# A change to a kernel

A Trainium2 kernel in raw Bass for eight cores. Each change is traced through the code before it is run; then its result is given, and at the end why.

## The inputs

The reference program's inputs, by name, type and shape, before any split over the cores:

~~~text
x: float32 [32, 64, 256]
ctx_2048: float32 [32, 64, 256]
L0_xattn_gamma: float32 [64]
L0_xattn_beta: float32 [64]
L0_xattn_Wq: float32 [512, 64]
L0_xattn_bq: float32 [512]
L0_xattn_Wkv: float32 [1024, 64]
L0_xattn_bkv: float32 [1024]
L0_xattn_Wo: float32 [64, 512]
L0_xattn_bo: float32 [64]
L1_xattn_ln1_w: float32 [256]
L1_xattn_ln1_b: float32 [256]
L1_xattn_ln2_w: float32 [256]
L1_xattn_ln2_b: float32 [256]
L1_xattn_maa_x: float32 [256]
L1_xattn_maa_w: float32 [256]
L1_xattn_maa_k: float32 [256]
L1_xattn_maa_v: float32 [256]
L1_xattn_maa_r: float32 [256]
L1_xattn_maa_g: float32 [256]
L1_xattn_maa_w1: float32 [256, 160]
L1_xattn_maa_w2: float32 [5, 32, 256]
L1_xattn_time_decay: float32 [256]
L1_xattn_decay_w1: float32 [256, 64]
L1_xattn_decay_w2: float32 [64, 256]
L1_xattn_faaaa: float32 [32, 8, 1]
L1_xattn_Wr: float32 [256, 256]
L1_xattn_Wk: float32 [256, 256]
L1_xattn_Wv: float32 [256, 256]
L1_xattn_Wg: float32 [256, 256]
L1_xattn_Wo: float32 [256, 256]
L1_xattn_gn_w: float32 [256]
L1_xattn_gn_b: float32 [256]
L1_xattn_fmaa_k: float32 [256]
L1_xattn_fmaa_r: float32 [256]
L1_xattn_fWk: float32 [256, 256]
L1_xattn_fWr: float32 [256, 256]
L1_xattn_fWv: float32 [256, 256]
~~~

## The kernel

This version passes the check below. Parts that the changes do not touch are left out, as marked.

~~~python
import numpy as np
import concourse.bass as bass
from concourse import mybir
from concourse.alu_op_type import AluOpType as ALU
from contextlib import ExitStack
from typing import Callable, NamedTuple
FP32 = mybir.dt.float32
FR = mybir.dt.float32r
BF16 = mybir.dt.bfloat16
ACT = mybir.ActivationFunctionType
CORES = 8
B_ALL, L, C = 32, 64, 256
B = B_ALL // CORES
P = 128
PAIRS = B // 2
CC = 64
HP = 4
H = 2 * HP
QT = C // P
UNITS = B * HP
T = B * L
TT = T // P
CT = C // P
HS = 8
MAA = 5
MD = 32
DD = 64
EPS = 1e-5
VECTORS = ["ln1_w", "ln1_b", "ln2_w", "ln2_b", "maa_x", "maa_w", "maa_k", "maa_v", "maa_r", "maa_g",
           "time_decay", "faaaa", "gn_w", "gn_b", "fmaa_k", "fmaa_r"]
SQUARES = ["Wr", "Wk", "Wv", "Wg", "Wo", "fWk", "fWr", "fWv"]
# ... lines 32 to 38 stand in the diff
    at, out = 0, {}
    for name, width in fields:
        out[name] = (at, width)
# ... lines 42 to 46 left out
def build(nc, dram):
    with ExitStack() as es:
        def sb(name, shape, dtype=FP32):
# ... lines 50 to 52 left out
        shared = Shared(nc, es, sb, sem)
        first = attention(nc, sb, sem, shared, dram)
        second = rwkv(nc, sb, sem, shared, dram)
# ... lines 56 to 82 left out
class Shared:
    def __init__(self, nc, es, sb, sem):
        self.psum = es.enter_context(nc.psum_tensor("psum", [P, 8 * 512], FP32))
        self.banks = [self.psum[:, b * 512:(b + 1) * 512] for b in range(8)]
        self.params = sb("params_sb", [P, WIDTH])
        self.X = sb("X", [P, PAIRS, C])
        self.ident = sb("ident", [P, P])
        self.eps = sb("eps", [P, 1])
# ... lines 91 to 93 left out
        self.norm1 = Norm(sb, sem, "time")
# ... lines 95 to 101 left out
        self.low_input = sem("low_input")
        self.low_product = sem("low_product")
    def par(self, name, *dims):
        at, width = OFF[name]
        v = self.params[:, at:at + width]
        return v.rearrange("p (a b) -> p a b", a=dims[0]) if dims else v
    def keep_clock(self, nc, bank, n):
        for _ in range(n):
            nc.tensor.matmul(bank[:, :], self.idle[:, 0:P], self.idle[:, :], start=True, stop=True)
class Norm:
    def __init__(self, sb, sem, name):
# ... lines 113 to 116 left out
        self.xa = sb("xa_" + name, [P, CT, B, L + 1])
# ... lines 118 to 123 left out
        self.turned = sem("turned_" + name)
        self.affine_done = sem("affine_done_" + name)
        self.state_in = sem("state_in_" + name)
        self.diff_done = sem("diff_done_" + name)
    def moments(self, nc, dve, X, j):
        nc.vector.bn_stats(self.stat[:, j, :], X[:, j, :]).then_inc(self.stats_done, 1)
        dve.wait_ge(self.stats_done, j + 1)
        nc.vector.bn_aggr(self.mom[:, j, :], self.stat[:, j, :]).then_inc(self.moments_done, 1)
    def inverse_std(self, nc, act, eps, j):
        act.wait_ge(self.moments_done, j + 1)
        nc.scalar.activation(self.rstd[:, j:j + 1], self.mom[:, j, 1:2], ACT.Ln, bias=eps[:, 0:1])\
            .then_inc(self.log_done, 1)
        act.wait_ge(self.log_done, j + 1)
        nc.scalar.activation(self.rstd[:, j:j + 1], self.rstd[:, j:j + 1], ACT.Exp, scale=-0.5)\
            .then_inc(self.rstd_done, 1)
    def normalise(self, nc, dve, X, j):
        dve.wait_ge(self.rstd_done, j + 1)
        nc.vector.tensor_scalar(self.xh[:, j, :], X[:, j, :], self.mom[:, j, 0:1], self.rstd[:, j:j + 1],
                                ALU.subtract, ALU.mult).then_inc(self.normalised, 1)
    def turn(self, nc, pe, banks, ident, tokens):
        for j in tokens:
            pe.wait_ge(self.normalised, j + 1)
            for c in range(CT):
                ins = nc.tensor.transpose(banks[c][:, j * P:(j + 1) * P], self.xh[:, j, c * P:(c + 1) * P],
                                          ident[:, :])
                if j == tokens[-1]:
                    ins.then_inc(self.turned, 1)
    def tokens_before(self, c, tokens):
        return by_sample(self.sx[:, c, :])[:, tokens, :], self.xa[:, c, tokens, 0:L], self.xa[:, c, tokens, 1:L + 1]
    def affine(self, nc, act, banks, weight, bias, samples, done=0):
        for c in range(CT):
            act.wait_ge(self.turned, done + c + 1)
            nc.scalar.activation(self.xa[:, c, samples, 1:L + 1], by_sample(banks[c][:, 0:T])[:, samples, :],
# ... lines 157 to 163 stand in the diff
def by_sample(t):
    return t.rearrange("p (b l) -> p b l", l=L)
PAIR_SAMPLES = [slice(0, 2), slice(2, 4)]
def low_inputs(nc, dve, shared, pair):
    N1 = shared.norm1
    samples, done = PAIR_SAMPLES[pair], CT * pair
    for c in range(CT):
        N1.diff(nc, dve, c, samples, done)
    for c in range(CT):
        dve.wait_ge(N1.diff_done, done + c + 1)
        difference, _, token = N1.tokens_before(c, samples)
        nc.vector.scalar_tensor_tensor(by_sample(shared.xx[:, c, :])[:, samples, :], difference,
                                       shared.par("maa_x")[:, c:c + 1], token, ALU.mult, ALU.add)\
            .then_inc(shared.low_input, 1)
def low_products(nc, pe, shared, pair, low_banks):
    maa_w1 = shared.par("maa_w1", CT)
    for bank, cols in zip(low_banks, (slice(0, P), slice(P, P + MD))):
        for ci in range(CT):
            pe.wait_ge(shared.low_input, CT * pair + ci + 1)
            ins = nc.tensor.matmul(bank, maa_w1[:, ci, cols], shared.xx[:, ci, pair * P:(pair + 1) * P],
                                   start=ci == 0, stop=ci == CT - 1)
        ins.then_inc(shared.low_product, 1)
def attention(nc, sb, sem, shared, dram):
    banks, X, ident, norm1 = shared.banks, shared.X, shared.ident, shared.norm1
# ... lines 188 to 195 left out
    HALF = [slice(0, CC), slice(CC, P)]
# ... lines 197 to 219 left out
    turned = banks[4:6]
# ... lines 221 to 229 left out
    def both_scores(g):
        first = shared.psum[:, 4 * (g % 2) * C:4 * (g % 2 + 1) * C]
# ... lines 232 to 266 left out
    probs_ready = sem("probs_ready")
# ... lines 268 to 289 left out
        for half in range(2):
# ... lines 291 to 299 left out
    def gpsimd(pool):
        pool.wait_ge(loaded0[2], 16)
        nc.gpsimd.tensor_copy(ident[:, :], par0("ident")).then_inc(ident_copied, 1)
        def normalise(g, h):
            s = g % 2
            pool.wait_ge(recip_ready, 2 * g + h + 1)
            for q in range(QT):
                n = 2 * h + q
                row = probs[:, g % PROBS, h, q, :]
                nc.gpsimd.tensor_scalar(row, row, recip[:, s, n:n + 1], 1.0, ALU.mult, ALU.mult)\
                    .then_inc(norm_ready, 1)
        for g in range(UNITS):
# ... lines 312 to 327 left out
            if g > UNITS // 2 and g % 2:
                per_unit = HS // (UNITS // 4)
                first = (g - UNITS // 2) // 2 * per_unit
# ... lines 331 to 333 left out
    def vector(dve):
# ... lines 335 to 372 left out
        def invert_sums(g, h):
            s, cols = g % 2, slice(2 * h, 2 * h + 2)
            dve.wait_ge(probs_ready, 4 * g + 2 * h + 2)
            nc.vector.reciprocal(recip[:, s, cols], sums[:, s, cols]).then_inc(recip_ready, 1)
        def take(kind, n):
            bank = product_banks(kind, n)
# ... lines 379 to 383 left out
            elif kind == "ln":
                dve.wait_ge(norm1.turned, CT)
                nc.vector.tensor_scalar(norm1.xa[:, 1, PAIR_SAMPLES[0], 1:L + 1], by_sample(bank[1][:, 0:P]),
                                        shared.par("ln1_w")[:, 1:2], shared.par("ln1_b")[:, 1:2], ALU.mult, ALU.add)\
                    .then_inc(norm1.affine_done, 1)
            else:
                dve.wait_ge(z_full, n + 1)
                nc.vector.tensor_copy(z[:, n, 1, :, :], by_head(bank[1])).then_inc(z_by_dve, 1)
        def take_pT(g):
# ... lines 393 to 395 left out
            nc.vector.tensor_copy(row_half(g, 1), blocks(turned[1])).then_inc(pT_by_dve, 1)
        def add_residual(m, part):
            i, s = divmod(m, 2)
            rows = HALF[s]
            if part == 0:
                dve.wait_ge(attended, HP * (m + 1))
                nc.vector.scalar_tensor_tensor(X[rows, i, :], acc[s][0:CC], out_bias[rows, 0:1], X[rows, i, :],
                                               ALU.add, ALU.add).then_inc(first_added, 1)
            else:
                dve.wait_ge(first_added, m + 1)
                nc.vector.tensor_tensor(X[rows, i, :], acc[s][CC:P], X[rows, i, :], ALU.add)\
                    .then_inc(residual_added, 1)
# ... lines 408 to 413 left out
        nc.vector.tensor_tensor(out_bias[:, :], par0("bo"), bias_out, ALU.add).then_inc(out_bias_ready, 1)
# ... lines 415 to 421 left out
        for g in range(UNITS):
# ... lines 423 to 425 left out
            if g in IN_SLOT:
                take(*IN_SLOT[g])
# ... lines 428 to 449 stand in the diff
            act.dma_start(p0[:, cols], dram["params0_dram"][:, cols]).then_inc(loaded0[part], 16)
        act.preload_act_table_set("natural_log_exp_and_others")
        act.wait_ge(eps_set, 1)
        act.wait_ge(gn_vars, 1)
        nc.scalar.activation(rstd[:, :], block_var, ACT.Ln, bias=shared.eps[:, 0:1]).then_inc(gn_log, 1)
        act.wait_ge(gn_log, 1)
        nc.scalar.activation(rstd[:, :], rstd[:, :], ACT.Exp, scale=-0.5).then_inc(gn_rstd, 1)
        act.wait_ge(qk_folded, 1)
        nc.scalar.activation(wqk[:, :, 0, :], qk_fold[0], ACT.Copy, scale=SCALE).then_inc(wqk_by_act, 1)
        act.wait_ge(qq_bias_ready, 2)
        def exps(g, h):
# ... lines 461 to 464 left out
            for q in range(QT):
                n = 2 * h + q
                nc.scalar.activation(probs[:, g % PROBS, h, q, :], scores(g, h)[:, q * C:(q + 1) * C], ACT.Exp,
                                     bias=neg_max[:, s, n:n + 1], accum_out=sums[:, s, n:n + 1])\
                    .then_inc(probs_ready, 1)
        def take(kind, n):
            bank = product_banks(kind, n)
# ... lines 472 to 476 left out
            elif kind == "ln":
                act.wait_ge(norm1.turned, CT)
                nc.scalar.activation(norm1.xa[:, 0, PAIR_SAMPLES[0], 1:L + 1], by_sample(bank[0][:, 0:P]),
                                     ACT.Identity, scale=shared.par("ln1_w")[:, 0:1],
                                     bias=shared.par("ln1_b")[:, 0:1]).then_inc(norm1.affine_done, 1)
            else:
                act.wait_ge(z_full, n + 1)
                nc.scalar.copy(z[:, n, 0, :, :], by_head(bank[0])).then_inc(z_by_act, 1)
        def take_pT(g):
# ... lines 486 to 488 left out
            nc.scalar.copy(row_half(g, 0), blocks(turned[0])).then_inc(pT_by_act, 1)
# ... lines 490 to 500 left out
        for g in range(UNITS):
# ... lines 502 to 504 left out
            if 0 < g < UNITS - 1:
                exps(g + 1, 0)
            if g in IN_SLOT:
                take(*IN_SLOT[g])
            if 0 < g < UNITS - 1:
# ... lines 510 to 517 stand in the diff
        pe.wait_ge(loaded0[0], 16)
        pe.wait_ge(stats_done, 2 * PAIRS)
        nc.tensor.matmul(block_mean, block, moments[:, :, 0], start=True, stop=True).then_inc(gn_means, 1)
        shared.keep_clock(nc, turned[1], 2)
        pe.wait_ge(loaded0[1], 16)
        for v in range(HP):
            for h, copy in HALF_PAIRS:
                ins = nc.tensor.matmul(qk_fold[h][HALF[copy], v, :], wq[HALF[h], v, :], wk[HALF[h], v, :],
                                       start=True, stop=True)
        ins.then_inc(qk_folded, 1)
        pe.wait_ge(gn_offsets, 3)
        nc.tensor.matmul(block_var, block, spread[:, :], start=True, stop=True).then_inc(gn_vars, 1)
        for v in range(HP):
            for rows in HALF:
                ins = nc.tensor.matmul(bias_fold[rows, v, :], wk[:, v, :], bq[:, v, :], start=True, stop=True)
        ins.then_inc(bias_folded, 1)
        shared.keep_clock(nc, turned[1], 6)
        def wait_taken(kind, n):
            if kind == "ln":
                pe.wait_ge(norm1.affine_done, CT)
# ... lines 538 to 540 left out
        def product(kind, n):
            bank = product_banks(kind, n)
            if kind == "qq":
# ... lines 544 to 548 left out
                for s in range(2):
                    ins = nc.tensor.matmul(bank[s][:, 0:C], wqk[HALF[s], v, :, :], xn[HALF[s], p, :],
                                           start=True, stop=True)
                ins.then_inc(qq_full, 1)
            elif kind == "ln":
                norm1.turn(nc, pe, bank, ident, [0])
            else:
# ... lines 556 to 558 left out
                for k in range(QT):
                    ins = nc.tensor.matmul(bank[k][:, :], cd[HALF[k], n, k * P:(k + 1) * P], wz[HALF[k], :, :, :],
                                           start=True, stop=True)
                ins.then_inc(z_full, 1)
        def score(g):
# ... lines 564 to 574 left out
            for q in range(QT):
                for h in range(2):
                    ins = nc.tensor.matmul(scores(g, h)[:, q * C:(q + 1) * C],
# ... lines 578 to 580 left out
        def turn(g):
            if g == 0:
                pe.wait_ge(ident_copied, 1)
                wait_taken("z", 0)
            else:
                pe.wait_ge(pT_by_act, g)
                pe.wait_ge(pT_by_dve, g)
            if g in IN_SLOT:
                wait_taken(*IN_SLOT[g])
            for h in range(2):
                pe.wait_ge(norm_ready, 4 * g + 2 * h + 2)
                for k in range(QT):
                    for q in range(QT):
                        for r, rows in enumerate(HALF):
                            ins = nc.tensor.transpose(blocks(turned[r])[:, (h * QT + k) * QT + q, :],
                                                      probs[rows, g % PROBS, h, q, k * P:(k + 1) * P],
                                                      ident[rows, rows])
            ins.then_inc(turned_ready, 1)
        def attend(g):
            m, v = divmod(g, HP)
            if g == 0:
                pe.wait_ge(qq_by_dve, HP)
            if v == 0:
                pe.wait_ge(z_by_act, m + 1)
                pe.wait_ge(z_by_dve, m + 1)
                if m > 1:
                    pe.wait_ge(residual_added, m - 1)
            pe.wait_ge(pT_by_act, g + 1)
            pe.wait_ge(pT_by_dve, g + 1)
            for k in range(QT):
                for h in range(2):
                    ins = nc.tensor.matmul(acc[m % 2][HALF[h]], z[:, m, k, 2 * v + h, :], pT[:, g % 2, h, k, :],
                                           start=v == 0 and k == 0, stop=v == HP - 1 and k == QT - 1,
                                           skip_group_check=True)
            ins.then_inc(attended, 1)
# ... lines 616 to 626 left out
        for v in range(HP):
            for h, copy in HALF_PAIRS:
                ins = nc.tensor.matmul(z_fold[h][HALF[copy], v, :], wv[HALF[h], v, :], wo[HALF[h], v, :],
                                       start=True, stop=True)
        ins.then_inc(z_folded, 1)
        score(1)
        pe.wait_ge(probs_ready, 4)
# ... lines 634 to 640 left out
        for g in range(UNITS):
            m, v = divmod(g, HP)
            if g + 2 < UNITS:
                score(g + 2)
            if g in IN_SLOT:
# ... lines 646 to 671 stand in the diff
    low1 = sb("low1", [P, T])
    low2 = sb("low2", [MD, T])
    xj = [sb(f"xj{j}", [P, CT, T]) for j in range(MAA)]
    dh = sb("dh", [DD, T])
    we = sb("we", [P, CT, T])
    r, k, v1, g, uk, own, yd, sq, rstd = (
        sb(n, [P, CT, T]) for n in ("r", "k", "v1", "g", "uk", "own", "yd", "sq", "group_rstd"))
    vhi, vlo = (sb(n, [P, CT, T], FR) for n in ("vhi", "vlo"))
# ... lines 680 to 682 left out
    s = sb("s", [P, RING, T])
    rs = sb("rs", [P, RING, T])
    spread_copy = sb("spread_copy", [P, 2, T])
# ... lines 686 to 692 stand in the diff
             "rs_by_pool", "rs_by_dve", "rs_summed", "squared", "group_var", "group_log", "group_rstd",
             "scaled", "gated", "output_product", "residual_added", "affine_by_dve",
             "key_input", "receptance_input", "key_product",
             "key_relu", "key_squared", "receptance_product", "receptance_tanh", "value_product", "value_gated",
             "output_ready", "stored"]
# ... lines 698 to 710 stand in the diff
    v_banks = [bank[2], bank[3]]
    var_bank = [banks[5][:, 0:T], banks[5][:, T:2 * T]]
    output_bank = [bank[2], bank[3]]
    key_bank, receptance_bank = [bank[4], bank[5]], [bank[0], bank[1]]
# ... lines 715 to 721 stand in the diff
    KV_BY_POOL = (3, 6, 9, 12)
    SPREADS = [0, 1, 3, 2, 4, 6, 5, 7, 9, 8, 10, 12, 11, 13, 14, 15]
    def spread_bank(n):
        return v_banks[SPREADS.index(n) % VRING]
    def kv_before(n):
        return sum(1 for m in range(n + 1) if m not in KV_BY_POOL)
    def wait_spread_taken(engine, n):
        if n in KV_BY_POOL:
            engine.wait_ge(S["spread_copied"], KV_BY_POOL.index(n) + 1)
        else:
            engine.wait_ge(S["kv_by_dve"], kv_before(n))
    def count(step, group):
        return sum(1 for n in range(step + 1) if (n in RS_BY_DVE) == group)
# ... lines 735 to 744 stand in the diff
        for b in range(TT):
            sp.wait_ge(S["output_ready"], sum(1 for piece in VALUES if piece[0] <= b))
# ... lines 747 to 756 stand in the diff
            pool.wait_ge(S["spread_copied"], at + 1)
            pool.wait_ge(S["k_taken"], c + 1)
            nc.gpsimd.tensor_tensor(a[:, n, :, 1:L], by_sample(spread_copy[:, at % 2, :])[:, :, 0:L - 1],
                                    by_sample(k[:, c, :])[:, :, 0:L - 1], ALU.mult).then_inc(S["kv_by_pool"], 1)
        for n, (c, t) in enumerate(STEPS):
# ... lines 762 to 770 left out
            nc.gpsimd.tensor_tensor(rs[:, n % RING, :], r[:, c, :], s[:, n % RING, :], ALU.mult)\
                .then_inc(S["rs_by_pool"], 1)
    def vector(dve):
        def mixed(dst, N, weight, c, done, samples):
            nc.vector.scalar_tensor_tensor(by_sample(dst[:, c, :])[:, samples, :],
                                           by_sample(N.sx[:, c, :])[:, samples, :],
# ... lines 777 to 810 stand in the diff
                .then_inc(S["v_low"], 1)
        def ruk(c):
            dve.wait_ge(S["r_taken"], c + 1)
            nc.vector.scalar_tensor_tensor(uk[:, c, :], k[:, c, :], vec["faaaa"][:, c:c + 1], r[:, c, :],
                                           ALU.mult, ALU.mult).then_inc(S["ruk_ready"], 1)
        def own_part(c):
            dve.wait_ge(S["ruk_summed"], c + 1)
            dve.wait_ge(S["v_taken"], c + 1)
            nc.vector.tensor_tensor(own[:, c, :], ruk_bank[c], v1[:, c, :], ALU.mult).then_inc(S["own_ready"], 1)
# ... lines 820 to 823 left out
        def place_decay(c):
            dve.wait_ge(S["decay_ready"], c + 1)
            dve.wait_ge(S["v_taken"], 1)
            nc.vector.tensor_copy(decay_in_psum[c], wd[:, c, :, :]).then_inc(S["decay_placed"], 1)
# ... lines 828 to 834 left out
        def step(n):
# ... lines 836 to 838 left out
            if n in KV_BY_POOL:
                dve.wait_ge(S["kv_by_pool"], KV_BY_POOL.index(n) + 1)
            else:
                dve.wait_ge(S["v_spread"], SPREADS.index(n) + 1)
                nc.vector.tensor_tensor(a[:, n, :, 1:L], by_sample(spread_bank(n))[:, :, 0:L - 1],
                                        by_sample(k[:, c, :])[:, :, 0:L - 1], ALU.mult).then_inc(S["kv_by_dve"], 1)
# ... lines 845 to 852 left out
            nc.vector.tensor_tensor_scan(s[:, n % RING, :], factors.rearrange("p b l -> p (b l)"),
                                         a[:, n, :, :].rearrange("p b l -> p (b l)"), 0.0,
                                         ALU.mult, ALU.add).then_inc(S["state_ready"], 1)
        def group_norm(c, part):
            if part == 0:
                dve.wait_ge(S["group_rstd"], c + 1)
                nc.vector.scalar_tensor_tensor(yd[:, c, :], y[c], shared.gn_half[:, 0, c:c + 1],
                                               rstd[:, c, :], ALU.mult, ALU.mult).then_inc(S["scaled"], 1)
            if part == 1:
                dve.wait_ge(S["scaled"], c + 1)
                dve.wait_ge(S["gate_ready"], c + 1)
# ... lines 864 to 871 stand in the diff
            if n in RS_BY_DVE:
                products_with_r(n)
            for between in BETWEEN.get(n, ()):
# ... lines 875 to 877 left out
        for c in range(CT):
            for part in range(2):
                group_norm(c, part)
# ... lines 881 to 891 left out
        dve.wait_ge(N2.turned, 2)
# ... lines 893 to 895 left out
        def difference(b):
            dve.wait_ge(N2.affine_done, 1 if b == 0 else 1 + CT)
# ... lines 898 to 900 left out
            samples = PAIR_SAMPLES[b]
# ... lines 902 to 914 left out
        for b in range(TT):
            dve.wait_ge(S["key_relu"], b + 1)
            nc.vector.tensor_tensor(kk[:, b, :], kk[:, b, :], kk[:, b, :], ALU.mult).then_inc(S["key_squared"], 1)
        def gate_value(n):
# ... lines 919 to 921 left out
            nc.vector.scalar_tensor_tensor(rr[:, b, cols], rr[:, b, cols], 1.0, bank_cols, ALU.add, ALU.mult)\
                .then_inc(S["value_gated"], 1)
        def add_value(n):
            b, cols, _ = VALUES[n]
            dve.wait_ge(S["value_gated"], n + 1)
            nc.vector.scalar_tensor_tensor(X[:, b, cols], rr[:, b, cols], 0.5, X[:, b, cols], ALU.mult, ALU.add)\
                .then_inc(S["output_ready"], 1)
        gate_value(0)
        add_value(0)
        for part in (gate_value, add_value):
# ... lines 932 to 943 stand in the diff
            act.wait_ge(S[name + "_product"], c + 1)
            if name == "v":
                act.wait_ge(S["v_low"], c + 1)
            nc.scalar.copy(to[:, c, :], bank[c]).then_inc(S[name + "_taken"], 1)
        def take_high_v(c):
            act.wait_ge(S["v_product"], c + 1)
            nc.scalar.copy(vhi[:, c, :], v_bank[c]).then_inc(S["v_high"], 1)
        def decay(c):
            act.wait_ge(S["decay_product"], c + 1)
            nc.scalar.activation(we[:, c, :], decay_bank[c], ACT.Exp, bias=vec["time_decay"][:, c:c + 1])\
# ... lines 954 to 957 left out
        def copy_spread(n):
            at = KV_BY_POOL.index(n)
            act.wait_ge(S["v_spread"], SPREADS.index(n) + 1)
# ... lines 961 to 963 left out
        def gate_tanh(c):
            act.wait_ge(S["gate_product"], c + 1)
            nc.scalar.activation(g[:, c, :], gate_bank[c], ACT.Tanh, scale=0.5).then_inc(S["gate_tanh"], 1)
# ... lines 967 to 982 left out
        for c in range(CT):
# ... lines 984 to 991 left out
            nc.scalar.activation(rstd[:, c, :], rstd[:, c, :], ACT.Exp, scale=-0.5).then_inc(S["group_rstd"], 1)
        def affine(b, c):
            act.wait_ge(N2.turned, CT * b + c + 1)
            nc.scalar.activation(N2.xa[:, c, PAIR_SAMPLES[b], 1:L + 1],
                                 by_sample(turn2[b][c][:, b * P:(b + 1) * P]), ACT.Identity,
                                 scale=vec["ln2_w"][:, c:c + 1], bias=vec["ln2_b"][:, c:c + 1])\
                .then_inc(N2.affine_done, 1)
# ... lines 999 to 1007 left out
        for b in range(TT):
            act.wait_ge(S["receptance_product"], b + 1)
            nc.scalar.activation(rr[:, b, :], receptance_bank[b], ACT.Tanh, scale=0.5)\
                .then_inc(S["receptance_tanh"], 1)
    def tensor(pe):
        def product(bank, w, src, cols):
            for ci in range(CT):
                ins = nc.tensor.matmul(bank, w[:, ci, cols], src[:, ci, :], start=ci == 0, stop=ci == CT - 1)
# ... lines 1016 to 1038 stand in the diff
            if (name, c) == ("v", 1):
                pe.wait_ge(S["decay_rate"], 1)
            if (name, c) == ("r", 1):
                pe.wait_ge(S["k_taken"], 2)
            to = {"k": k_bank, "v": v_bank, "r": r_bank}[name][c]
            product(to, W["W" + name], xj[SRC[name]], tile(c)).then_inc(S[name + "_product"], 1)
        def project_decay(c):
            if c == 0:
                pe.wait_ge(S["decay_tanh"], 1)
            else:
                pe.wait_ge(S["r_taken"], 1)
            nc.tensor.matmul(decay_bank[c], decay_w2[0:DD, tile(c)], dh[:, :], start=True, stop=True)\
                .then_inc(S["decay_product"], 1)
        def sum_ruk(c):
            pe.wait_ge(S["ruk_ready"], c + 1)
            if c == 0:
                pe.wait_ge(S["v_taken"], 2)
            else:
                pe.wait_ge(S["own_ready"], 1)
# ... lines 1058 to 1064 stand in the diff
            product(gate_bank[c], W["Wg"], xj[SRC["g"]], tile(c)).then_inc(S["gate_product"], 1)
        def spread_v(at):
# ... lines 1067 to 1073 stand in the diff
            nc.tensor.matmul(spread_bank(n), shared.spread[:, t, :], vhi[:, c, :], start=True, stop=False)
            nc.tensor.matmul(spread_bank(n), shared.spread[:, t, :], vlo[:, c, :], start=False, stop=True)\
                .then_inc(S["v_spread"], 1)
        def sum_rs(n):
# ... lines 1078 to 1084 stand in the diff
            pe.wait_ge(S["own_ready"], c + 1)
            nc.tensor.matmul(y[c], centre8, own[:, c, :], start=False, stop=False)
        def variance(c):
            pe.wait_ge(S["squared"], c + 1)
            if c == 0:
                pe.wait_ge(S["own_ready"], 2)
# ... lines 1091 to 1116 stand in the diff
        for n in range(NS):
            if n + VRING < NS:
                spread_v(n + VRING)
            for between in BETWEEN.get(n, ()):
# ... lines 1121 to 1128 left out
        def token_product(bank, src, w, done, ready):
            for ci in range(CT):
                pe.wait_ge(ready, ci + 1)
                for b in range(TT):
                    ins = nc.tensor.matmul(bank[b], src[:, ci, b * P:(b + 1) * P], w[:, ci, :],
                                           start=ci == 0, stop=ci == CT - 1)
                    if ci == CT - 1:
                        ins.then_inc(done, 1)
# ... lines 1137 to 1142 left out
        def key(b):
            for c in range(CT):
                for ci in range(CT):
                    if c == 0:
                        pe.wait_ge(S["key_input"], CT * b + ci + 1)
                    ins = nc.tensor.matmul(key_bank[b][:, tile(c)], W["fWk"][:, ci, tile(c)],
                                           fk[:, ci, b * P:(b + 1) * P], start=ci == 0, stop=ci == CT - 1)
            ins.then_inc(S["key_product"], 1)
        def receptance(b):
            pe.wait_ge(S["receptance_input"], CT * (b + 1))
            for ci in range(CT):
                ins = nc.tensor.matmul(receptance_bank[b], fr[:, ci, b * P:(b + 1) * P], W["fWr"][:, ci, :],
                                       start=ci == 0, stop=ci == CT - 1)
            ins.then_inc(S["receptance_product"], 1)
        def value(b, cols, bank_cols):
            pe.wait_ge(S["key_squared"], b + 1)
            for ci in range(CT):
                ins = nc.tensor.matmul(bank_cols, kk[:, b, tile(ci)], W["fWv"][:, ci, cols],
                                       start=ci == 0, stop=ci == CT - 1)
            ins.then_inc(S["value_product"], 1)
# ... lines 1163 to 1182 left out
def tiles(a):
    return a.reshape(-1, P, a.shape[1]).transpose(1, 0, 2).reshape(P, -1)
def pack0(inputs):
# ... lines 1186 to 1189 left out
    def by_head(w):
        pairs = w.reshape(HP, 2, CC, -1)
        full = np.zeros((HP, 2, CC, 2, w.shape[1]), w.dtype)
        for h in range(2):
            full[:, h, :, h] = pairs[:, h]
        return tiles(full.reshape(HP * P, -1))
    f = {"wq": tiles(l0("Wq")), "wk": tiles(l0("Wkv")[:HP * P]), "wv": tiles(l0("Wkv")[HP * P:]),
         "bq": by_head(l0("bq")[:, None]), "wo": tiles(np.ascontiguousarray(l0("Wo").T)),
         "bv": l0("bkv")[HP * P:].reshape(HP, P).T,
         "gamma": twice(l0("gamma")[:, None]), "beta": twice(l0("beta")[:, None]), "bo": twice(l0("bo")[:, None]),
         **constants0()}
    return np.ascontiguousarray(np.concatenate([f[name] for name, _ in FIELDS0], 1))
def pack(inputs):
    def l1(name):
        return np.asarray(inputs["L1_xattn_" + name])
    def padded(a):
# ... lines 1206 to 1217 stand in the diff
    for name in SQUARES:
        f[name] = tiles(l1(name).T)
    return np.ascontiguousarray(np.concatenate([f[name] for name, _ in FIELDS], 1))
def kernel(**inputs):
    import concourse.bacc as bacc
    from concourse.bass_utils import run_bass_kernel_spmd
    x = np.asarray(inputs["x"])
    context = np.asarray(inputs["ctx_2048"])
# ... lines 1226 to 1235 left out
    dram = {n: nc.dram_tensor(n, v.shape, FP32, kind="ExternalInput").ap() for n, v in in_maps[0].items()}
    dram["out_dram"] = nc.dram_tensor("out_dram", (PAIRS, P, C), FP32, kind="ExternalOutput").ap()
# ... lines 1238 to 1240 left out
~~~

## The check

Each version is built for the chip and then run in the instruction-level simulator with its race detector on. The run must end, and the outputs must be finite and agree with the reference within bounds. A version can fail by a data race, a semaphore race, a deadlock, NaN or inf, wrong values, a read of memory that it has not written, or a refusal by the build. The simulator fills memory that was never written with NaN and refuses most reads of bytes that still belong to an earlier tile. The race detector takes semaphore waits and drains, with what follows from them, as order. Queue order serves between TensorE's matmuls and transposes, except in the row-tile case below; on another engine it does not order a compute instruction's write after an earlier compute instruction's read, whatever the distance. It also counts as data races, when nothing orders them, two engines on one PSUM bank and 32-partition quadrant, reads included; two matmuls from different row tiles of one tiling mode into one bank and quadrant; and two Pool instructions in which different Q7 cores both read or both write the same 16 partitions, the cores being counted from each operand's start partition. A wait on an engine's compute instruction covers its earlier compute instructions. Most reads of SBUF or PSUM bytes last written under another tensor's name are refused, padding included.

## Change 1, to the kernel above

~~~diff
--- before.py
+++ after.py
@@ -32,7 +32,7 @@
 FIELDS0 = [("block", P), ("gamma", 1), ("beta", 1), ("wq", HP * CC), ("wk", HP * CC), ("bq", 2 * HP),
            ("wv", HP * CC), ("wo", HP * CC), ("bv", HP), ("bo", 1), ("ident", P)]
 FIELDS = [*[(n, CT) for n in VECTORS],
-          ("maa_w1", CT * MAA * MD), ("maa_w2", 4 * C), ("maa_w2g", C), ("decay_w1", CT * DD), ("decay_w2", C),
+          ("maa_w1", CT * MAA * MD), ("maa_w2", C), ("maa_w2g", C), ("decay_w1", CT * DD), ("decay_w2", C),
           *[(n, CT * C) for n in SQUARES],
           ("ones8", P), ("mean8", P), ("centre8", P), ("spread", HS * P), ("gather", HS * P)]
 def offsets(fields):
@@ -157,7 +157,7 @@
                                  ACT.Identity, scale=weight[:, c:c + 1], bias=bias[:, c:c + 1])\
                 .then_inc(self.affine_done, 1)
     def diff(self, nc, dve, c, samples, done=0):
-        dve.wait_ge(self.affine_done, done + (c + 1 if done else CT))
+        dve.wait_ge(self.affine_done, done + CT)
         dve.wait_ge(self.state_in, 1)
         difference, before, token = self.tokens_before(c, samples)
         nc.vector.tensor_tensor(difference, before, token, ALU.subtract).then_inc(self.diff_done, 1)
@@ -428,22 +428,25 @@
             if g + 2 < UNITS:
                 row_max(g + 2)
             if g + 1 < UNITS:
+                if g == UNITS - 2:
+                    low_inputs(nc, dve, shared, 0)
                 for h in range(2) if g > 0 else (1,):
                     invert_sums(g + 1, h)
-            if m > 0 and v in (1, 2):
+            if 0 < m < B - 1 and v in (1, 2):
                 add_residual(m - 1, v - 1)
+            if g == UNITS - 1:
+                for part in range(2):
+                    add_residual(B - 2, part)
             if m == B - 2 and v == 3:
                 dve.wait_ge(residual_added, 2)
                 norm1.moments(nc, dve, X, 0)
             if m == B - 1 and v == 0:
                 norm1.normalise(nc, dve, X, 0)
         take_pT(UNITS - 1)
-        low_inputs(nc, dve, shared, 0)
         for part in range(2):
             add_residual(B - 1, part)
         dve.wait_ge(residual_added, B)
         norm1.moments(nc, dve, X, 1)
-        norm1.normalise(nc, dve, X, 1)
     def scalar(act):
         for part in range(2):
             cols = slice(*PARTS0[part:part + 2])
@@ -510,8 +513,8 @@
                 exps(g + 1, 1)
             if m == B - 2 and v == 3:
                 norm1.inverse_std(nc, act, shared.eps, 0)
+        act.preload_act_table(ACT.Tanh)
         take_pT(UNITS - 1)
-        norm1.inverse_std(nc, act, shared.eps, 1)
     def tensor(pe):
         pe.wait_ge(idle_set, 1)
         shared.keep_clock(nc, turned[1], 10)
@@ -646,26 +649,29 @@
                 pe.wait_ge(pT_by_act, g)
                 pe.wait_ge(pT_by_dve, g)
                 product(*IN_SLOT[g])
-            if g > 0:
+            if g == UNITS - 1:
+                pe.wait_ge(probs_ready, 4 * UNITS)
+                low_products(nc, pe, shared, 0, low_banks_of(shared, 0))
+                turn(g)
                 attend(g - 1)
-            turn(g)
+            else:
+                if g > 0:
+                    attend(g - 1)
+                turn(g)
             if g == 0:
                 pe.wait_ge(probs_ready, 8)
                 shared.keep_clock(nc, banks[2], 3)
         attend(UNITS - 1)
-        low_products(nc, pe, shared, 0, low_banks_of(shared, 0))
-        shared.keep_clock(nc, banks[0], 7)
     return Layer(sync, gpsimd, vector, scalar, tensor)
 def low_banks_of(shared, pair):
-    if pair == 0:
-        return shared.banks[6][:, 0:P], shared.banks[6][0:MD, P:2 * P]
-    return shared.banks[4][:, 0:P], shared.banks[5][0:MD, 0:P]
+    first, second = ((2, 3), (7, 6))[pair]
+    return shared.banks[first][:, 0:P], shared.banks[second][0:MD, T:T + P]
 def rwkv(nc, sb, sem, shared, dram):
     par, banks, X, ident = shared.par, shared.banks, shared.X, shared.ident
     N1, N2, wd, a = shared.norm1, shared.norm2, shared.wd, shared.a
     ones8, mean8, centre8 = par("ones8"), par("mean8"), par("centre8")
     gather = par("gather", HS)
-    maa_w1, maa_w2, maa_w2g = par("maa_w1", CT), par("maa_w2", 4), par("maa_w2g")
+    maa_w1, maa_w2, maa_w2g = par("maa_w1", CT), par("maa_w2"), par("maa_w2g")
     decay_w1, decay_w2 = par("decay_w1", CT), par("decay_w2")
     W = {n: par(n, CT) for n in SQUARES}
     vec = {n: par(n) for n in VECTORS}
@@ -686,7 +692,8 @@
     fk, fr = (sb(n, [P, CT, T]) for n in ("fk", "fr"))
     kk = sb("kk", [P, TT, CT * P])
     rr = sb("rr", [P, TT, C])
-    names = ["low_tanh", "mix_product", "mix_difference", "mixed_by_dve", "mixed_by_pool",
+    names = ["low_tanh", "mix_product", "g_mix_product", "mix_difference", "w_mixed", "k_mixed", "v_mixed",
+             "r_mixed", "g_mixed",
              "decay_low", "decay_tanh", "decay_product", "decay_rate", "decay_ready", "k_product", "k_taken",
              "v_product", "v_taken", "v_high", "v_low", "r_product", "r_taken", "ruk_ready", "ruk_summed",
              "own_ready", "gate_product", "gate_tanh", "gate_ready", "v_spread", "kv_by_dve", "kv_by_pool", "spread_copied", "decay_placed", "state_ready",
@@ -698,13 +705,11 @@
     S = {n: sem("l1_" + n) for n in names}
     decay_low = banks[6][0:DD, 0:T]
     bank = [bank[:, 0:T] for bank in banks]
-    turn1 = y = [bank[0], bank[1]]
+    y = [bank[0], bank[1]]
+    turn1 = [bank[4], bank[5]]
     turn2 = [[bank[0], bank[1]], [bank[7], bank[6]]]
-    mix_banks = [[bank[2], bank[3]], [bank[0], bank[1]], [bank[2], bank[3]], [bank[0], bank[1]], [bank[0], bank[1]]]
-    MIX_BEFORE = {2: 0, 3: 1, 4: 3}
-    HALVES = [slice(0, P), slice(P, T)]
-    def mix_count(i, c=CT - 1, half=1):
-        return CT * i + c + 1 + (2 * CT if half else 0)
+    g_mix_bank = [bank[0], bank[1]]
+    PAIR_TOKENS = [slice(0, P), slice(P, T)]
     k_bank, v_bank, decay_bank, r_bank = [bank[7], bank[7]], [bank[4], bank[5]], [bank[5], bank[6]], [bank[6], bank[7]]
     ruk_bank, gate_bank = [bank[5], bank[5]], [bank[6], bank[7]]
     decay_in_psum = [by_sample(banks[4][:, c * T:(c + 1) * T]) for c in range(CT)]
@@ -715,7 +720,16 @@
     VALUES = [(0, slice(0, C), bank[2]), (1, slice(0, P), bank[3][:, 0:P]), (1, slice(P, C), bank[4][:, 0:P])]
     MIX = ("w", "k", "v", "r", "g")
     SRC = {"w": 0, "k": 1, "v": 2, "r": 3, "g": 4}
-    MIXED_BY_POOL = ("k", "r")
+    BY_PAIR = ("w", "v", "k")
+    DIFFERENCES = [*[(name, c, pair) for pair in range(PAIRS) for name in BY_PAIR for c in range(CT)],
+                   *[(name, c, None) for name in ("r", "g") for c in range(CT)]]
+    def mix_bank(name, c, pair):
+        if name == "g":
+            return g_mix_bank[c]
+        tokens = slice(0, T) if pair is None else PAIR_TOKENS[pair]
+        return banks[SRC[name]][:, c * T:(c + 1) * T][:, tokens]
+    def difference_count(name, pair, c=CT - 1):
+        return DIFFERENCES.index((name, c, pair)) + 1
     STEPS = [(c, t) for c in range(CT) for t in range(HS)]
     NS = len(STEPS)
     RS_BY_DVE = (NS - 1,)
@@ -735,10 +749,6 @@
     def wait_rs(engine, n):
         by_dve = n in RS_BY_DVE
         engine.wait_ge(S["rs_by_dve" if by_dve else "rs_by_pool"], count(n, by_dve))
-    def wait_mixed(engine, name):
-        by_pool = name in MIXED_BY_POOL
-        own = [m for m in MIX if (m in MIXED_BY_POOL) == by_pool]
-        engine.wait_ge(S["mixed_by_pool" if by_pool else "mixed_by_dve"], own.index(name) + 1)
     def tiles_by_sample(t):
         return t.rearrange("p c (b l) -> p c b l", b=B)
     def sync(sp):
@@ -747,10 +757,9 @@
             sp.dma_start(dram["out_dram"][b], X[:, b, :]).then_inc(S["stored"], 16)
         sp.wait_ge(S["stored"], 16 * TT)
     def gpsimd(pool):
-        for name in MIXED_BY_POOL:
-            pool.wait_ge(S["mix_difference"], mix_count(MIX.index(name)))
-            x = tiles_by_sample(xj[SRC[name]][:, :, :])
-            nc.gpsimd.tensor_tensor(x, x, N1.xa[:, :, :, 1:L + 1], ALU.add).then_inc(S["mixed_by_pool"], 1)
+        pool.wait_ge(S["mix_difference"], difference_count("r", None))
+        x = tiles_by_sample(xj[SRC["r"]][:, :, :])
+        nc.gpsimd.tensor_tensor(x, x, N1.xa[:, :, :, 1:L + 1], ALU.add).then_inc(S["r_mixed"], 1)
         def products_with_k(n):
             c = STEPS[n][0]
             at = KV_BY_POOL.index(n)
@@ -777,34 +786,39 @@
                                            vec[weight][:, c:c + 1], N.xa[:, c, samples, 1:L + 1],
                                            ALU.mult, ALU.add).then_inc(done, 1)
         dve.wait_ge(shared.constants_ready, 3 + HS)
-        for c in range(CT):
-            dve.wait_ge(N1.turned, CT + c + 1)
-            nc.vector.tensor_scalar(N1.xa[:, c, PAIR_SAMPLES[1], 1:L + 1], by_sample(turn1[c][:, P:T]),
-                                    vec["ln1_w"][:, c:c + 1], vec["ln1_b"][:, c:c + 1], ALU.mult, ALU.add)\
-                .then_inc(N1.affine_done, 1)
-        low_inputs(nc, dve, shared, 1)
-        def add_token(name):
-            dve.wait_ge(S["mix_difference"], mix_count(MIX.index(name)))
-            x = tiles_by_sample(xj[SRC[name]][:, :, :])
-            nc.vector.tensor_tensor(x, x, N1.xa[:, :, :, 1:L + 1], ALU.add).then_inc(S["mixed_by_dve"], 1)
-        def mix_difference(i, c, half=None):
-            name = MIX[i]
-            tokens = slice(0, T) if half is None else HALVES[half]
-            dve.wait_ge(S["mix_product"], mix_count(i, c, 0 if half == 0 else 1))
-            nc.vector.scalar_tensor_tensor(xj[SRC[name]][:, c, tokens], mix_banks[i][c][:, tokens],
+        def add_token(name, pair):
+            dve.wait_ge(S["mix_difference"], difference_count(name, pair))
+            tokens, samples = (slice(0, T), slice(0, B)) if pair is None else (PAIR_TOKENS[pair], PAIR_SAMPLES[pair])
+            x = xj[SRC[name]][:, :, tokens].rearrange("p c (b l) -> p c b l", l=L)
+            nc.vector.tensor_tensor(x, x, N1.xa[:, :, samples, 1:L + 1], ALU.add).then_inc(S[name + "_mixed"], 1)
+        def mix_difference(name, c, pair):
+            tokens = slice(0, T) if pair is None else PAIR_TOKENS[pair]
+            if name == "g":
+                dve.wait_ge(S["g_mix_product"], c + 1)
+            else:
+                dve.wait_ge(S["mix_product"], PAIRS if pair is None else pair + 1)
+            nc.vector.scalar_tensor_tensor(xj[SRC[name]][:, c, tokens], mix_bank(name, c, pair),
                                            vec["maa_" + name][:, c:c + 1], N1.sx[:, c, tokens],
                                            ALU.add, ALU.mult).then_inc(S["mix_difference"], 1)
-        def mix_in(i, half=None):
+        for c in range(CT):
+            mix_difference("w", c, 0)
+        N1.normalise(nc, dve, X, 1)
+        add_token("w", 0)
+        mix_difference("v", 0, 0)
+        dve.wait_ge(N1.turned, CT + 1)
+        nc.vector.tensor_scalar(N1.xa[:, 0, PAIR_SAMPLES[1], 1:L + 1], by_sample(turn1[0][:, P:T]),
+                                vec["ln1_w"][:, 0:1], vec["ln1_b"][:, 0:1], ALU.mult, ALU.add)\
+            .then_inc(N1.affine_done, 1)
+        low_inputs(nc, dve, shared, 1)
+        mix_difference("v", 1, 0)
+        add_token("v", 0)
+        for c in range(CT):
+            mix_difference("k", c, 0)
+        add_token("k", 0)
+        for name in BY_PAIR:
             for c in range(CT):
-                mix_difference(i, c, half)
-            if MIX[i] not in MIXED_BY_POOL and half != 0:
-                add_token(MIX[i])
-        for i in range(2):
-            mix_in(i, 0)
-        for i in range(2):
-            mix_in(i, 1)
-        for i in range(2, MAA - 1):
-            mix_in(i)
+                mix_difference(name, c, 1)
+            add_token(name, 1)
         def v_low(c):
             dve.wait_ge(S["v_high"], c + 1)
             nc.vector.tensor_tensor(vlo[:, c, :], v_bank[c], vhi[:, c, :].bitcast(FP32), ALU.subtract)\
@@ -864,8 +878,10 @@
                 nc.vector.scalar_tensor_tensor(yd[:, c, :], yd[:, c, :], shared.gn_half[:, 1, c:c + 1],
                                                g[:, c, :], ALU.add, ALU.mult).then_inc(S["gated"], 1)
         v_low(0)
-        BETWEEN = {0: [lambda: place_decay(0)], 1: [lambda: mix_difference(MAA - 1, 0)], 2: [lambda: mix_difference(MAA - 1, 1)],
-                   3: [lambda: ruk(0)], 4: [lambda: v_low(1)], 5: [lambda: add_token("g")],
+        for c in range(CT):
+            mix_difference("r", c, None)
+        BETWEEN = {0: [lambda: place_decay(0)], 1: [lambda: mix_difference("g", 0, None)], 2: [lambda: mix_difference("g", 1, None)],
+                   3: [lambda: ruk(0)], 4: [lambda: v_low(1)], 5: [lambda: add_token("g", None)],
                    6: [lambda: place_decay(1)], 7: [lambda: ruk(1)], 8: [lambda: own_part(0)], 13: [lambda: own_part(1)]}
         for n in range(NS):
             step(n)
@@ -932,12 +948,19 @@
             for n in range(1, len(VALUES)):
                 part(n)
     def scalar(act):
+        def low_tanh(pair):
+            for n, (low, bank) in enumerate(zip((low1, low2), low_banks_of(shared, pair))):
+                act.wait_ge(shared.low_product, 2 * pair + n + 1)
+                nc.scalar.activation(low[:, pair * P:(pair + 1) * P], bank, ACT.Tanh).then_inc(S["low_tanh"], 1)
+        low_tanh(0)
+        act.preload_act_table_set("natural_log_exp_and_others")
+        N1.inverse_std(nc, act, shared.eps, 1)
+        act.wait_ge(N1.turned, 2 * CT)
+        nc.scalar.activation(N1.xa[:, 1, PAIR_SAMPLES[1], 1:L + 1], by_sample(turn1[1][:, P:T]), ACT.Identity,
+                             scale=vec["ln1_w"][:, 1:2], bias=vec["ln1_b"][:, 1:2]).then_inc(N1.affine_done, 1)
         act.preload_act_table(ACT.Tanh)
-        for pair in range(PAIRS):
-            for n, (low, bank) in enumerate(zip((low1, low2), low_banks_of(shared, pair))):
-                act.wait_ge(shared.low_product, 2 if pair == 0 else 2 + n + 1)
-                nc.scalar.activation(low[:, pair * P:(pair + 1) * P], bank, ACT.Tanh).then_inc(S["low_tanh"], 1)
-        act.wait_ge(S["decay_low"], 1)
+        low_tanh(1)
+        act.wait_ge(S["decay_low"], PAIRS)
         nc.scalar.activation(dh[:, :], decay_low, ACT.Tanh).then_inc(S["decay_tanh"], 1)
         def take(name, c):
             to, bank = {"k": (k, k_bank), "r": (r, r_bank), "v": (v1, v_bank)}[name]
@@ -1016,23 +1039,48 @@
             return ins
         def tile(c):
             return slice(c * P, (c + 1) * P)
-        N1.turn(nc, pe, turn1, ident, [1])
-        def mix(i, half=None):
-            j = SRC[MIX[i]]
-            tokens = slice(0, T) if half is None else HALVES[half]
-            w, src = (maa_w2g[0:MD], low2) if j == 4 else (maa_w2[:, j], low1)
-            pe.wait_ge(S["low_tanh"], 1 if half == 0 else 4 if j == 4 else 3)
+        def mix(pair):
+            pe.wait_ge(S["low_tanh"], 2 if pair == 0 else 3)
+            if pair > 0:
+                pe.wait_ge(S["mix_difference"], difference_count("k", pair - 1))
             for c in range(CT):
-                if half == 1:
-                    pe.wait_ge(S["mix_difference"], mix_count(i, c, 0))
-                if i in MIX_BEFORE:
-                    pe.wait_ge(S["mix_difference"], mix_count(MIX_BEFORE[i], c))
-                nc.tensor.matmul(mix_banks[i][c][:, tokens], w[:, tile(c)], src[:, tokens],
-                                 start=True, stop=True).then_inc(S["mix_product"], 1)
+                for name in MIX[:4]:
+                    j = SRC[name]
+                    rows = slice(j * MD, (j + 1) * MD)
+                    ins = nc.tensor.matmul(mix_bank(name, c, pair), maa_w2[rows, tile(c)],
+                                           low1[rows, PAIR_TOKENS[pair]], start=True, stop=True)
+            ins.then_inc(S["mix_product"], 1)
+        def mix_g():
+            pe.wait_ge(S["low_tanh"], 2 * PAIRS)
+            pe.wait_ge(S["mix_difference"], difference_count("k", 1))
+            for c in range(CT):
+                nc.tensor.matmul(g_mix_bank[c], maa_w2g[0:MD, tile(c)], low2[:, :], start=True, stop=True)\
+                    .then_inc(S["g_mix_product"], 1)
+        def project_low_decay(pair):
+            pe.wait_ge(S["w_mixed"], pair + 1)
+            if pair == 1:
+                pe.wait_ge(S["low_tanh"], 2 * PAIRS)
+            tokens = PAIR_TOKENS[pair]
+            for ci in range(CT):
+                ins = nc.tensor.matmul(decay_low[:, tokens], decay_w1[:, ci, :], xj[SRC["w"]][:, ci, tokens],
+                                       start=ci == 0, stop=ci == CT - 1)
+            ins.then_inc(S["decay_low"], 1)
+        def project_v(pair):
+            pe.wait_ge(S["v_mixed"], pair + 1)
+            if pair == 0:
+                pe.wait_ge(N1.affine_done, 2 * CT)
+            tokens = PAIR_TOKENS[pair]
+            for ci in range(CT):
+                ins = nc.tensor.matmul(v_bank[0][:, tokens], W["Wv"][:, ci, tile(0)], xj[SRC["v"]][:, ci, tokens],
+                                       start=ci == 0, stop=ci == CT - 1)
+            if pair == 1:
+                ins.then_inc(S["v_product"], 1)
         def project(name, c):
-            if c == 0:
-                wait_mixed(pe, name)
-            if name in ("k", "v") and c == 0:
+            if (name, c) == ("k", 0):
+                pe.wait_ge(S["k_mixed"], PAIRS)
+            if (name, c) == ("r", 0):
+                pe.wait_ge(S["r_mixed"], 1)
+            if (name, c) == ("k", 0):
                 pe.wait_ge(S["low_tanh"], 2 * PAIRS)
             if (name, c) == ("k", 1):
                 pe.wait_ge(S["k_taken"], 1)
@@ -1058,7 +1106,7 @@
             nc.tensor.matmul(ruk_bank[c], ones8, uk[:, c, :], start=True, stop=True).then_inc(S["ruk_summed"], 1)
         def project_gate(c):
             if c == 0:
-                wait_mixed(pe, "g")
+                pe.wait_ge(S["g_mixed"], 1)
                 pe.wait_ge(S["decay_rate"], 2)
             else:
                 pe.wait_ge(S["r_taken"], 2)
@@ -1067,7 +1115,7 @@
             n = SPREADS[at]
             c, t = STEPS[n]
             if at == 0:
-                pe.wait_ge(S["mix_difference"], mix_count(2))
+                pe.wait_ge(S["mix_difference"], difference_count("r", None))
             if at >= VRING:
                 wait_spread_taken(pe, SPREADS[at - VRING])
             pe.wait_ge(S["v_low"], c + 1)
@@ -1078,7 +1126,7 @@
             c, t = STEPS[n]
             wait_rs(pe, n)
             if n == 0:
-                pe.wait_ge(S["mix_difference"], mix_count(MAA - 1))
+                pe.wait_ge(S["mix_difference"], difference_count("g", None))
             nc.tensor.matmul(y[c], gather[:, t, :], rs[:, n % RING, :], start=t == 0, stop=t == HS - 1)\
                 .then_inc(S["rs_summed"], 1)
         def add_own(c):
@@ -1091,26 +1139,21 @@
             else:
                 pe.wait_ge(S["group_log"], 1)
             nc.tensor.matmul(var_bank[c], mean8, sq[:, c, :], start=True, stop=True).then_inc(S["group_var"], 1)
-        mix(0, 0)
+        mix(0)
+        shared.keep_clock(nc, banks[5], 9)
+        N1.turn(nc, pe, turn1, ident, [1])
+        project_low_decay(0)
         low_products(nc, pe, shared, 1, low_banks_of(shared, 1))
-        pe.wait_ge(N1.affine_done, 2 * CT)
-        mix(1, 0)
-        mix(0, 1)
-        mix(1, 1)
-        mix(2)
-        wait_mixed(pe, "w")
-        for ci in range(CT):
-            ins = nc.tensor.matmul(decay_low, decay_w1[:, ci, :], xj[SRC["w"]][:, ci, :],
-                                   start=ci == 0, stop=ci == CT - 1)
-        ins.then_inc(S["decay_low"], 1)
-        mix(3)
-        project("v", 0)
+        project_v(0)
+        mix(1)
+        project_low_decay(1)
+        project_v(1)
+        project_decay(0)
         project("k", 0)
-        project_decay(0)
         for n in range(VRING):
             spread_v(n)
         project("r", 0)
-        mix(4)
+        mix_g()
         BETWEEN = {0: [lambda: project("k", 1)], 2: [lambda: project("v", 1)], 3: [lambda: project_decay(1)],
                    4: [lambda: project("r", 1)], 6: [lambda: sum_ruk(0)],
                    7: [lambda: project_gate(0)], 10: [lambda: sum_ruk(1), lambda: add_own(0)], 11: [lambda: project_gate(1)]}
@@ -1206,12 +1249,7 @@
         full = np.zeros((P, a.shape[1]), a.dtype)
         full[:a.shape[0]] = a
         return full
-    def rows_alone(a):
-        full = np.zeros((len(a), MD, len(a), C), a.dtype)
-        for j, rows in enumerate(a):
-            full[j, :, j] = rows
-        return full.reshape(P, -1)
-    f = {"maa_w1": tiles(l1("maa_w1")), "maa_w2": rows_alone(l1("maa_w2")[:4]), "maa_w2g": padded(l1("maa_w2")[4]),
+    f = {"maa_w1": tiles(l1("maa_w1")), "maa_w2": l1("maa_w2")[:4].reshape(P, C), "maa_w2g": padded(l1("maa_w2")[4]),
          "decay_w1": tiles(l1("decay_w1")), "decay_w2": padded(l1("decay_w2")), **constants()}
     for name in VECTORS:
         f[name] = l1(name).reshape(CT, P).T
~~~

### Trace

1. Hunks in order.
- FIELDS: `maa_w2` narrows from 4*C to C columns, so `params` shrinks.
- `Norm.diff`: always waits `affine_done` >= done + CT.
- Attention DVE: `low_inputs` for pair 0 moves to g=14; residual 2 moves to g=15; `normalise` of pair 1 leaves.
- Attention ACT: Tanh preload added; `inverse_std` of pair 1 leaves.
- Attention PE: at g=15, a wait on `probs_ready`, then `low_products`, `turn`, `attend(14)`; the final keep_clock goes.
- `low_banks_of`: banks 2,3 for pair 0 and 7,6 for pair 1.
- rwkv names and banks: `turn1` is banks 4,5; mix products use banks 0..3; g uses banks 0,1; `DIFFERENCES` replaces `mix_count`.
- Pool adds only r. DVE, ACT and PE heads are rewritten per pair.
- `pack`: `maa_w2` becomes a plain reshape.

2. Weights. `l1("maa_w2")[:4].reshape(P, C)` puts matrix j in rows 32j..32j+31. The matmul takes `maa_w2[rows, tile(c)]` with `low1[rows, ...]`, the same rows j*MD. `low_products` writes `maa_w1` columns 0..127, so low1 row 32j belongs to j. The product equals that of the old zero-padded form. The starts 0/32/64/96 are among the tile positions that the Trainium skill's TensorE page lists.

3. Do different row tiles meet in one bank? `mix_bank` gives `banks[SRC[name]][:, c*T:(c+1)*T][:, tokens]`: w, k, v, r use row tiles 0, 1, 2, 3 and banks 0, 1, 2, 3. For c=1 each tile returns to its own bank at columns 256 on. `mix(1)` keeps the same pairing. `mix_g` uses row tile 0 into banks 0 and 1, and bank 1 was last written by tile 1. It first waits `mix_difference` >= `difference_count("k", 1)` = 12, and DVE difference 12 follows `mix_product` >= 2. So tile 1's write is complete by semaphore. Every mix matmul is start and stop in one, so clearing a bank's bits harms no open sum.

4. Counts. `DIFFERENCES` reads w0 w1 v0 v1 k0 k1 (1..6) for pair 0, the same for pair 1 (7..12), then r 13,14 and g 15,16. DVE issues w,w, v c=0, v c=1, k,k, then w,v,k for pair 1, then r after `v_low(0)`, then g at steps 1 and 2. This matches. `mix(1)` waits 6, so DVE has left banks 0..2; bank 3 has no DVE reader until 13. `spread_v` at 0 waits 14, which frees banks 2,3. `sum_rs(0)` waits 16, which frees banks 0,1. `mix_product` reaches 2, and r waits for PAIRS = 2.

5. PE at g=15. `both_scores(15)` is columns 1024..2047, banks 2,3. `probs_ready` >= 64 means all exps have finished, and these follow the row maxima through `neg_max`. Banks 0..3 therefore have no reader when `low_products` writes 2,3. Can that wait block? `score(15)` is issued at g=13 and ACT issues exps(15) in its iteration 14. The hidden probs-ring wait can only concern earlier turns, and `turn(14)` is already issued. `low_input` comes from DVE iteration 14.

6. DVE at g=14: does `low_inputs` wait on later DVE work? It needs `affine_done` 2, half of it DVE's own "ln" take. The take at 14 stands before this point, so slots 13 or 14 work; slot 15 would hang. `IN_SLOT` is left out, as is the producer of `state_in`. `normalise` for pair 0 is issued at g=12, and nothing printed puts either event later. `invert_sums(15)` follows, so Pool, `turn(15)` and `take_pT(15)` can proceed. `turn(15)` before `attend(14)` needs only pT 15 and `norm_ready` 64.

7. Residuals. m=1 and m=2 handle residuals 0 and 1 at g=5,6 and 9,10. `attend(12)` waits `residual_added` 2, which is met. Residual 2 at g=15 waits attended 12, issued at PE g=12. The tail adds residual 3, waits 4 and takes the moments of pair 1.

8. ACT tail: `take_pT(15)`, `low_tanh(0)`, log/exp preload, `inverse_std(1)`, affine c=1 after `turned` 4, Tanh preload, `low_tanh(1)`. PE: `mix(0)` (low_tanh 2), keep_clock on bank 5, turn (normalised 2), `project_low_decay(0)` (w_mixed 1), low products of pair 1. DVE: w differences, normalise, add w, v difference, affine c=0 after `turned` 3, `low_inputs(1)`. Chain: rstd 2, normalised 2, turned 4, affine_done 4, low_input 4, low_product 4, low_tanh 4. No link points back.

9. `affine_done` has two incrementers; can a wait be met by the wrong one? Pair 0 gives 2 and pair 1 gives 2. The waits are 2 and 4, each the whole total so far. Pair 1's turn cannot run before DVE has passed the pair 0 wait, since its normalise comes later on DVE. The old c+1 wait would have been ambiguous; the new one is not. Norm2's `difference` prints its own counts, 1 and 1+CT; a hidden `N2.diff` call would see the new count, but none is printed.

10. Banks 4..7.
- Bank 5: keep_clock comes after `attend(15)` waited pT_by_dve 16. ACT reads bank 5 while DVE reads bank 4. `project_v(0)` waits `affine_done` 4 before writing bank 4, and `project_decay(0)` into bank 5 is queued later.
- Bank 6: `project_low_decay(0)` writes columns 0..127 and closes. The low2 product then writes rows 0..31, columns 256..383. ACT reads it, and `project_low_decay(1)` waits `low_tanh` 4. The start flag clears only bits, so the finished half stays.
- Bank 7: ACT's read ends at `low_tanh` 3, and k waits for 4. PE fills bank 6 while ACT may read bank 7, a different bank.
- Bank 4: `project_v(1)` opens after group 0 has closed, and `v_product` comes only then. DVE and ACT are ordered by `v_high` and `v_low`.

11. Do accumulator banks meet the new writes? The layout of `acc` is hidden. `project_low_decay(0)` and the pair 1 low products follow `w_mixed` or `low_input`, which DVE issues after its last residual was waited for. Banks 0..3 carried the scores meanwhile, so no accumulator can sit there.

12. SBUF order. Pair slices of sx, xa, xx and xj are disjoint. `add_token` waits for the differences. Reads of sx pair 1 follow `diff_done` 3 for c=0 and 4 for c=1; the xa c=1 written by ACT is covered by `affine_done` 4. Pool's r add waits 14 and touches only xj[3]. `project("k", 0)` waits `k_mixed` 2; `project("r", 0)` waits `r_mixed` 1.

13. Tail of the reorder: `project_decay(0)` now precedes k. It waits `decay_tanh`, which needs `decay_low` 2 from the already queued `project_low_decay(1)`. `spread_v` waits 14 and `v_low` 1; DVE reaches both after `v_product` 1 from `project_v(1)`. Neither needs the r projection or the g products, which PE queues later. The hidden ACT order cannot block this, since both decay and k products are issued without waiting for each other's takes.

14. Forecast: no fault follows from the printed lines. The riskiest new access is the row-tile write of `mix_g` into bank 1, closed by `difference_count("k", 1)`. What risk is left lies in the hidden slot of "ln" and in `state_in` against the earlier `low_inputs`. The version is expected to pass.

Verdict before the run: it passes the check (chance of passing: 83 in 100).

### Result

The version passed the check.

## Why change 1 passed

A near version failed with a data race:

~~~text
PsumBankConflict: PSUM bank conflict (core 0): Activation READ(psum) and the earlier PE WRITE(psum) both use PSUM bank 7, partitions 0-31, and nothing orders them: the earlier instruction is PE instruction #513 and engine Activation is only synchronized with PE instructions through #511.
Prior Instruction I-1753 :  PE Matmult wait:S[low_input]>=4 out=[dt.float32@psum_set+3712:[[4096, 32], [1, 128]]] in=[dt.float32@xx_set+384:[[512, 128], [1, 128]], dt.float32@params_sb_set+320:[[7776, 128], [1, 32]]] start_tensor_calc=False stop_tensor_calc=True tile_size=(128, 32) tile_position=(0, 0)  update:S[low_product]++1
[cut]
~~~

From that version to this one:

~~~diff
--- before.py
+++ after.py
@@ -665,6 +665,6 @@
     return Layer(sync, gpsimd, vector, scalar, tensor)
 def low_banks_of(shared, pair):
-    bank = shared.banks[2 if pair == 0 else 7]
-    return bank[:, 0:P], bank[0:MD, P:2 * P]
+    first, second = ((2, 3), (7, 6))[pair]
+    return shared.banks[first][:, 0:P], shared.banks[second][0:MD, T:T + P]
 def rwkv(nc, sb, sem, shared, dram):
     par, banks, X, ident = shared.par, shared.banks, shared.X, shared.ident
@@ -1059,4 +1059,6 @@
         def project_low_decay(pair):
             pe.wait_ge(S["w_mixed"], pair + 1)
+            if pair == 1:
+                pe.wait_ge(S["low_tanh"], 2 * PAIRS)
             tokens = PAIR_TOKENS[pair]
             for ci in range(CT):
~~~

The easiest place to break is pair 1's handover from PE to ACT. `low_tanh(1)` starts on the first product at `low_product` 3, while PE may still be making the second. The PSUM page of the Trainium skill and the check both forbid two engines on one bank and quadrant, reads included.

The near version put both products in bank 7, the second at `bank[0:MD, P:2 * P]`. Its message shows this: output offset 3712 = 7·512 + 128, 32 partitions, `low_input`>=4, `update:S[low_product]++1`. That is PE #513, while Activation is synchronized only through #511. The Activation read is likely the first Tanh of `low_tanh(1)`; the message does not quote it.

Here `((2, 3), (7, 6))[pair]` gives each product its own bank, so ACT reads bank 7 while PE fills bank 6. For pair 0 there is no such overlap: ACT reaches `low_tanh(0)` only after `take_pT(UNITS - 1)`, which copies what `turn(15)` wrote, and PE issues `turn(15)` after both products. Bank 6 also holds `decay_low`, so `project_low_decay(1)` could meet ACT's read of the second product. `pe.wait_ge(S["low_tanh"], 2 * PAIRS)`, a wait for 4, closes that. Removing this wait alone was not run.

The kernel before the change used banks 4 and 5 for pair 1. For pair 0 it shared bank 6 but waited for `low_product` 2 before either read.

The trace in hindsight. Step 10 decided it: "PE fills bank 6 while ACT may read bank 7, a different bank", together with the wait for `low_tanh` 4 before `project_low_decay(1)`. Step 14 instead ranked `mix_g` as riskiest.

Step 12 is false in "touches only xj[3]": the Pool add also reads `N1.xa[:, :, :, 1:L + 1]`. Those reads are ordered, because `mix_difference` 14 comes after DVE has waited for `affine_done` 4.

Steps 5, 6 and 11 leaned on left-out lines: the probs ring, `IN_SLOT` with `state_in`, and the place of `acc`. Step 9 left a hidden `N2.diff` call open. In the simulator the pass settles all of these as harmless; it settles nothing about the chip.

To carry over. When a consumer is changed to start after the first of two PSUM products, and the second product does not wait for that read, check that the second product's bank or quadrant differs from the one being read. Then check that the next PE write into each of the two banks waits for that bank's read.
